# Whole kernel in raw Bass: gated cross-attention followed by a ternary-weight gated FFN, over five hand-synchronised engine streams

A Trainium2 kernel in raw Bass, reviewed for correctness before it was run.

## The reference

~~~python
import numpy as np
import jax
import jax.numpy as jnp
def _softmax(x, axis=-1):
    return jax.nn.softmax(x, axis=axis)
def _gelu(x):
    return jax.nn.gelu(x, approximate=True)
def _silu(x):
    return jax.nn.silu(x)
def _sigmoid(x):
    return jax.nn.sigmoid(x)
def _layernorm(x, axis=-1, eps=1e-05):
    m = jnp.mean(x, axis=axis, keepdims=True)
    v = jnp.var(x, axis=axis, keepdims=True)
    return (x - m) / jnp.sqrt(v + eps)
def _scatter_add(tgt, idx, src, axis=0):
    return tgt.at[idx].add(src)
def _segment_sum(src, seg, n):
    return jax.ops.segment_sum(src, seg, n)
kernel_name = 'mk_flamingo_gated_d1_seqx_r8_734b95'
def setup_inputs(seed: int=0):
    np.random.seed(seed)
    _w = jnp.asarray
    def _rec_inputs():
        import jax
        import jax.numpy as jnp
        _rk = jax.random.key(seed)
        x = -0.000125 + 0.9999 * jax.random.normal(jax.random.fold_in(_rk, 1), (8, 128, 256), jnp.float32)
        _lenS = 128 - jax.random.randint(jax.random.fold_in(_rk, 7), (8,), 0, max(1, 128 // 4) + 1, jnp.int32)
        _lenS2 = 128 - jax.random.randint(jax.random.fold_in(_rk, 8), (8,), 0, max(1, 128 // 4) + 1, jnp.int32)
        _ctx_2048P = jax.random.normal(jax.random.fold_in(_rk, 11), (8, 16, 256), jnp.float32)
        _ctx_2048c = jax.random.dirichlet(jax.random.fold_in(_rk, 511), 0.3 * jnp.ones((16,), jnp.float32), (8, 128))
        _ctx_2048t = jnp.einsum('bsk,bkd->bsd', _ctx_2048c, _ctx_2048P)
        _ctx_2048t = _ctx_2048t * jax.lax.rsqrt(jnp.mean(jnp.square(_ctx_2048t)) + 1e-12) * 0.953939
        ctx_2048 = -1.52775e-05 + 0.999936 * (_ctx_2048t + 0.3 * jax.random.normal(jax.random.fold_in(_rk, 611), (8, 128, 256), jnp.float32))
        _g = jax.random.normal(jax.random.fold_in(_rk, 9001), (2, 1), jnp.float32)
        _g = jnp.sign(_g) * jnp.maximum(jnp.abs(_g), 1.0) + (_g == 0) * 1.0
        g_xattn = _g[0]
        g_ffn = _g[1]
        return (x, ctx_2048, g_xattn, g_ffn)
    x, ctx_2048, g_xattn, g_ffn = _rec_inputs()
    def _L0_xattn_setup():
        import jax, jax.numpy as jnp
        import numpy as np
        B, D_IN, D_OUT, W = (16, 128, 128, 256)
        key = jax.random.key(seed)
        kq, kk, kv, kwq, kwk, kwv = jax.random.split(key, 6)
        scale = 1.0 / np.sqrt(D_IN).astype(np.float32)
        return {'Q': jax.random.normal(kq, (B, D_IN, W), jnp.float32), 'K': jax.random.normal(kk, (B, D_IN, W), jnp.float32), 'V': jax.random.normal(kv, (B, D_IN, W), jnp.float32), 'WQ': jax.random.normal(kwq, (D_OUT, D_IN), jnp.float32) * scale, 'WK': jax.random.normal(kwk, (D_OUT, D_IN), jnp.float32) * scale, 'WV': jax.random.normal(kwv, (D_OUT, D_IN), jnp.float32) * scale}
    _L0_xattn_all = _L0_xattn_setup()
    _L0_xattn_in = {k: v for k, v in _L0_xattn_all.items() if k in ('WQ', 'WK', 'WV')}
    del _L0_xattn_all
    def _L0_ffn_setup():
        import jax, jax.numpy as jnp
        import numpy as np
        EPS = 1e-05
        def rms_norm(x):
            return x * jax.lax.rsqrt(jnp.mean(x * x, axis=-1, keepdims=True) + EPS)
        def act_quant(x):
            scale = 127.0 / jnp.clip(jnp.max(jnp.abs(x), axis=-1, keepdims=True), 1e-05)
            q = jnp.clip(jnp.round(x * scale), -128.0, 127.0) / scale
            return x + jax.lax.stop_gradient(q - x)
        def weight_quant(w):
            scale = 1.0 / jnp.clip(jnp.mean(jnp.abs(w)), 1e-05)
            q = jnp.clip(jnp.round(w * scale), -1.0, 1.0) / scale
            return w + jax.lax.stop_gradient(q - w)
        def bitlinear158(x, w, b):
            xq = act_quant(rms_norm(x))
            wq = weight_quant(w)
            return jnp.einsum('bsd,od->bso', xq, wq) + b
        def layer_norm(x, g, b):
            mu = jnp.mean(x, axis=-1, keepdims=True)
            var = jnp.mean((x - mu) ** 2, axis=-1, keepdims=True)
            return (x - mu) * jax.lax.rsqrt(var + EPS) * g + b
        key = jax.random.key(seed)
        ks = jax.random.split(key, 3)
        d, inner = (256, 1024)
        x = jax.random.normal(ks[0], (4, 256, d), dtype=jnp.float32)
        w1 = jax.random.normal(ks[1], (inner, d), dtype=jnp.float32) * 0.02
        b1 = jnp.zeros((inner,), jnp.float32)
        ln_g = jnp.ones((inner,), jnp.float32)
        ln_b = jnp.zeros((inner,), jnp.float32)
        w2 = jax.random.normal(ks[2], (d, inner), dtype=jnp.float32) * 0.02
        b2 = jnp.zeros((d,), jnp.float32)
        return {'x': x, 'w1': w1, 'b1': b1, 'ln_g': ln_g, 'ln_b': ln_b, 'w2': w2, 'b2': b2}
    _L0_ffn_all = _L0_ffn_setup()
    _L0_ffn_in = {k: v for k, v in _L0_ffn_all.items() if k in ('w1', 'b1', 'ln_g', 'ln_b', 'w2', 'b2')}
    del _L0_ffn_all
    return {'x': x, 'ctx_2048': ctx_2048, 'g_xattn': g_xattn, 'g_ffn': g_ffn, 'L0_xattn_WQ': _L0_xattn_in['WQ'], 'L0_xattn_WK': _L0_xattn_in['WK'], 'L0_xattn_WV': _L0_xattn_in['WV'], 'L0_ffn_w1': _L0_ffn_in['w1'], 'L0_ffn_b1': _L0_ffn_in['b1'], 'L0_ffn_ln_g': _L0_ffn_in['ln_g'], 'L0_ffn_ln_b': _L0_ffn_in['ln_b'], 'L0_ffn_w2': _L0_ffn_in['w2'], 'L0_ffn_b2': _L0_ffn_in['b2']}
def reference(x, ctx_2048, g_xattn, g_ffn, L0_xattn_WQ, L0_xattn_WK, L0_xattn_WV, L0_ffn_w1, L0_ffn_b1, L0_ffn_ln_g, L0_ffn_ln_b, L0_ffn_w2, L0_ffn_b2):
    import jax
    import jax.numpy as jnp
    def _L0_xattn_ref(Q, K, V, WQ, WK, WV):
        import jax, jax.numpy as jnp
        import numpy as np
        B, D_IN, D_OUT, W = (16, 128, 128, 256)
        Qd = jnp.einsum('oi,bis->bos', WQ, Q)
        Kd = jnp.einsum('oi,bis->bos', WK, K)
        Vd = jnp.einsum('oi,bis->bos', WV, V)
        d_out = Qd.shape[1]
        seq = Qd.shape[2]
        scores = jnp.einsum('bos,bot->bst', Qd, Kd) / jnp.asarray(d_out, jnp.float32) ** 0.5
        idx = jnp.arange(seq)
        mask = jnp.where(idx[:, None] > idx[None, :], -jnp.inf, 0.0).astype(scores.dtype)
        scores = scores + mask
        p = jax.nn.softmax(scores, axis=1)
        return jnp.einsum('bos,bst->bot', Vd, p)
    def _L0_ffn_ref(x, w1, b1, ln_g, ln_b, w2, b2):
        import jax, jax.numpy as jnp
        import numpy as np
        EPS = 1e-05
        def rms_norm(x):
            return x * jax.lax.rsqrt(jnp.mean(x * x, axis=-1, keepdims=True) + EPS)
        def act_quant(x):
            scale = 127.0 / jnp.clip(jnp.max(jnp.abs(x), axis=-1, keepdims=True), 1e-05)
            q = jnp.clip(jnp.round(x * scale), -128.0, 127.0) / scale
            return x + jax.lax.stop_gradient(q - x)
        def weight_quant(w):
            scale = 1.0 / jnp.clip(jnp.mean(jnp.abs(w)), 1e-05)
            q = jnp.clip(jnp.round(w * scale), -1.0, 1.0) / scale
            return w + jax.lax.stop_gradient(q - w)
        def bitlinear158(x, w, b):
            xq = act_quant(rms_norm(x))
            wq = weight_quant(w)
            return jnp.einsum('bsd,od->bso', xq, wq) + b
        def layer_norm(x, g, b):
            mu = jnp.mean(x, axis=-1, keepdims=True)
            var = jnp.mean((x - mu) ** 2, axis=-1, keepdims=True)
            return (x - mu) * jax.lax.rsqrt(var + EPS) * g + b
        h = jax.nn.silu(bitlinear158(x, w1, b1))
        h = jax.nn.gelu(h, approximate=False)
        h = layer_norm(h, ln_g, ln_b)
        return bitlinear158(h, w2, b2)
    x = x + jnp.tanh(g_xattn[0]) * _L0_xattn_ref(_layernorm(x, axis=-1), ctx_2048, ctx_2048, L0_xattn_WQ, L0_xattn_WK, L0_xattn_WV)
    x = x + jnp.tanh(g_ffn[0]) * _L0_ffn_ref(_layernorm(x, axis=-1), L0_ffn_w1, L0_ffn_b1, L0_ffn_ln_g, L0_ffn_ln_b, L0_ffn_w2, L0_ffn_b2)
    return x
_drawn_inputs = setup_inputs
def setup_inputs(seed=0):
    import zlib
    import numpy as np
    out = dict(_drawn_inputs(seed))
    spreads = {'L0_ffn_b1': (0.0, 0.1),
     'L0_ffn_ln_g': (1.0, 0.2),
     'L0_ffn_ln_b': (0.0, 0.1),
     'L0_ffn_b2': (0.0, 0.1)}
    factors = {}
    for name, (base, spread) in spreads.items():
        noise = np.random.default_rng([zlib.crc32(name.encode()), seed]).standard_normal(out[name].shape)
        drawn = base * np.exp(spread * noise) if base else spread * noise
        out[name] = jnp.asarray(drawn.astype(out[name].dtype))
    for name, factor in factors.items():
        out[name] = (out[name] * factor).astype(out[name].dtype)
    return out
~~~

## The kernel

A first version; none has passed the check yet.

The kernel computes layer norm, cross-attention with a tanh gate, a second norm and a BitNet-style two-layer FFN for eight batches, with every intermediate kept in SBUF and all eight PSUM banks assigned by hand. WQ and WK are folded into one matrix, and the scores are built transposed so that the softmax runs along the free axis. Quantisation adds the constant `ROUND`, so that the low half of each fp32 word is the fp16 number 1536+q, which PE transposes and DVE turns into an exact bf16 integer. The first bias enters PSUM as a nine-row bf16 outer product, and batches run in two groups of four so that the second group's attention overlaps the first group's FFN.

~~~python
import concourse.bass as bass
from concourse import mybir
from contextlib import ExitStack
EPS = 1e-5
ROUND = 12609024.0
HALF_OFFSET = 1536.0
MASKED = -1e30
GROUPS = [[0, 1, 2, 3], [4, 5, 6, 7]]
def build(nc, x, ctx_in, g_xattn, g_ffn, WQ, WK, WV, w1, b1, ln_g, ln_b, w2, b2, out):
    f32, f16, bf16 = mybir.dt.float32, mybir.dt.float16, mybir.dt.bfloat16
    ALU, ACT, AX = mybir.AluOpType, mybir.ActivationFunctionType, mybir.AxisListType
    NB, P, W = x.shape
    F = w1.shape[0]
    NT = W // P
    NF = F // P
    HF = F // 2
    SCALE = float(P) ** -0.5
    NS = P + W
    with ExitStack() as ctx:
        def sb(name, shape, dt=f32):
            return ctx.enter_context(nc.sbuf_tensor(name, shape, dt))
        def pb(name, shape, dt=f32):
            return ctx.enter_context(nc.psum_tensor(name, shape, dt))
        def sem(name):
            return ctx.enter_context(nc.semaphore(name))
        xs = sb("xs", [P, NB, W])
        cs = sb("cs", [P, NB, W])
        wq_sb, wk_sb, wv_sb = sb("wq_sb", [P, P]), sb("wk_sb", [P, P]), sb("wv_sb", [P, P])
        w1_sb = sb("w1_sb", [P, NF, W])
        w2_sb = sb("w2_sb", [P, NT, F])
        lng = sb("lng", [P, F])
        lnb = sb("lnb", [P, F])
        b2_sb = sb("b2_sb", [P, W])
        gates = sb("gates", [P, 2])
        b1_row = sb("b1_row", [1, F])
        id32, id16, idbf = sb("id32", [P, P]), sb("id16", [P, P], f16), sb("idbf", [P, P], bf16)
        mask = sb("mask", [P, P], bf16)
        ones = sb("ones", [P, P])
        neg_half = sb("neg_half", [P, NB])
        m_sb = sb("m_sb", [P, P])
        wvT = sb("wvT", [P, P])
        w1T = sb("w1T", [P, NT, F], bf16)
        w2T = sb("w2T", [P, NF, W], bf16)
        b1_part = sb("b1_part", [1, 3, F], bf16)
        b1_rest = sb("b1_rest", [1, 2, F])
        b1_nine = sb("b1_nine", [9, F], bf16)
        tb2 = sb("tb2", [P, W])
        tg = sb("tg", [P, 2])
        wabs = sb("wabs", [P, 2])
        wmean = sb("wmean", [P, 2])
        wscale = sb("wscale", [P, 2])
        dq1 = sb("dq1", [P, 1])
        dq2 = sb("dq2", [P, 1])
        sq1 = sb("sq1", [P, 1])
        dq2g = sb("dq2g", [P, 1])
        bn0 = sb("bn0", [P, NB, 6])
        mv0 = sb("mv0", [P, NB, 2])
        ve0 = sb("ve0", [P, NB])
        rstd0 = sb("rstd0", [P, NB])
        xn = sb("xn", [P, NB, W])
        hs = sb("hs", [P, NB, W])
        vs = sb("vs", [P, NB, NT, P])
        nmax = sb("nmax", [P, NB, 2])
        nbias = sb("nbias", [P, NB, 2])
        den = sb("den", [P, NB, 2])
        rden = sb("rden", [P, NB, 2])
        p_sb = sb("p_sb", [P, NB, NS])
        pT = sb("pT", [P, 2, NS])
        x1 = sb("x1", [P, NB, W])
        bn1 = sb("bn1", [P, NB, 6])
        mv1 = sb("mv1", [P, NB, 2])
        ve1 = sb("ve1", [P, NB])
        c1 = sb("c1", [P, NB])
        xc = sb("xc", [P, NB, W])
        amax1 = sb("amax1", [P, NB])
        ymax1 = sb("ymax1", [P, NB])
        rec1 = sb("rec1", [P, NB])
        qs1 = sb("qs1", [P, NB])
        deq1 = sb("deq1", [P, NB])
        stot = sb("stot", [P, NB, 3])
        srest = sb("srest", [P, NB, 2, 3])
        snine = sb("snine", [P, NB, 3, 3], bf16)
        xqT = sb("xqT", [P, NB, NT, P], bf16)
        snT = sb("snT", [9, NB, P], bf16)
        h = sb("h", [P, NB, F])
        t_sb = sb("t_sb", [P, 2, F])
        junk = sb("junk", [P, 2, 2, F], bf16)
        hsum = sb("hsum", [P, NB])
        nmean = sb("nmean", [P, NB])
        mean2 = sb("mean2", [P, NB])
        hvar = sb("hvar", [P, NB])
        ve2 = sb("ve2", [P, NB])
        rstd2 = sb("rstd2", [P, NB])
        ysq = sb("ysq", [P, NB])
        ve3 = sb("ve3", [P, NB])
        rr = sb("rr", [P, NB])
        amax2 = sb("amax2", [P, NB])
        ymax2 = sb("ymax2", [P, NB])
        rec2 = sb("rec2", [P, NB])
        qs2 = sb("qs2", [P, NB])
        deq2 = sb("deq2", [P, NB])
        hqT = sb("hqT", [P, 2, NF, P], bf16)
        x1b = sb("x1b", [P, NB, W])
        o_sb = sb("o_sb", [P, NB, W])
        HV = pb("HV", [P, 512])
        SC = pb("SC", [P, 512])
        PT = pb("PT", [P, 512])
        OX = pb("OX", [P, 512])
        F1 = [pb("F1a", [P, HF]), pb("F1b", [P, HF])]
        HT = pb("HT", [P, F], f16)
        F2 = pb("F2", [P, 512])
        ox_q = OX[:, W:W + P].bitcast(f16)
        ox_s = OX[0:9, W + P:W + P + P // 2].bitcast(bf16)
        x_chunks = [(0, 1), (1, 2), (2, 4), (4, 8)]
        x_in = [sem(f"x_in{i}") for i in range(len(x_chunks))]
        c_in = [sem(f"c_in{i}") for i in range(len(x_chunks))]
        wqk_in, wv_in, w1_in, w2_in = sem("wqk_in"), sem("wv_in"), sem("w1_in"), sem("w2_in")
        lng_in, lnb_in, b2_in, gates_in, b1_in = sem("lng_in"), sem("lnb_in"), sem("b2_in"), sem("gates_in"), sem("b1_in")
        b1_nine_in, out_done = sem("b1_nine_in"), sem("out_done")
        consts = sem("consts")
        ID32, ONES, NEGHALF, ID16, IDBF, MASK = 2, 3, 4, 5, 6, 8
        m_ready, m_taken, wvT_ready, wvT_taken = sem("m_ready"), sem("m_taken"), sem("wvT_ready"), sem("wvT_taken")
        wabs_done, wsum_ready, wscale_done = sem("wabs_done"), sem("wsum_ready"), sem("wscale_done")
        w1q_done, w2q_done, w1T_ready, w1T_done, w2T_ready, w2T_done = (
            sem("w1q_done"), sem("w2q_done"), sem("w1T_ready"), sem("w1T_done"), sem("w2T_ready"), sem("w2T_done"))
        tanh_done, dq2_done, tb2_done, b1_part_done = sem("tanh_done"), sem("dq2_done"), sem("tb2_done"), sem("b1_part_done")
        mv0_done, xn_done = sem("mv0_done"), sem("xn_done")
        hv_ready = sem("hv_ready")
        hv_taken = sem("hv_taken")
        scores_ready, nbias_done, exp_done, rden_done = sem("scores_ready"), sem("nbias_done"), sem("exp_done"), sem("rden_done")
        p_done, pT_ready, pT_taken = sem("p_done"), sem("pT_ready"), sem("pT_taken")
        attn_ready, x1_done, mv1_done, c1_done, xc_done = (
            sem("attn_ready"), sem("x1_done"), sem("mv1_done"), sem("c1_done"), sem("xc_done"))
        qs1_done, deq1_done, stot_done, xq_done, snine_done = (
            sem("qs1_done"), sem("deq1_done"), sem("stot_done"), sem("xq_done"), sem("snine_done"))
        xqT_ready, xqT_taken = sem("xqT_ready"), sem("xqT_taken")
        f1_ready, silu_done, gelu_done, nmean_done, hvar_done, rstd2_done = (
            sem("f1_ready"), sem("silu_done"), sem("gelu_done"), sem("nmean_done"), sem("hvar_done"), sem("rstd2_done"))
        t_done, y_done, ysq_done, rr_done, qs2_done, deq2_done = (
            sem("t_done"), sem("y_done"), sem("ysq_done"), sem("rr_done"), sem("qs2_done"), sem("deq2_done"))
        hq_done, hqT_ready, hqT_taken, f2_ready, x1b_done, o_done = (
            sem("hq_done"), sem("hqT_ready"), sem("hqT_taken"), sem("f2_ready"), sem("x1b_done"), sem("o_done"))
        act_chain, dve_chain, pool_chain = sem("act_chain"), sem("dve_chain"), sem("pool_chain")
        def chunk_of(b):
            return next(i for i, (a, z) in enumerate(x_chunks) if a <= b < z)
        def chained(engine, chain):
            count = [0]
            def link(instruction):
                count[0] += 1
                instruction.then_inc(chain, 1)
                engine.wait_ge(chain, count[0])
            return link
        block = ctx.enter_context(nc.Block())
        @block.sync
        def _(sp):
            def batches(t, i):
                a, z = x_chunks[i]
                return t[a:z].rearrange("b p w -> p b w")
            def load_chunk(i):
                a, z = x_chunks[i]
                sp.dma_start(xs[:, a:z, :], batches(x, i)).then_inc(x_in[i], 16)
                sp.dma_start(cs[:, a:z, :], batches(ctx_in, i)).then_inc(c_in[i], 16)
            sp.dma_start(xs[:, 0:1, :], batches(x, 0)).then_inc(x_in[0], 16)
            sp.dma_start(wq_sb[:, :], WQ).then_inc(wqk_in, 16)
            sp.dma_start(wk_sb[:, :], WK).then_inc(wqk_in, 16)
            sp.dma_start(wv_sb[:, :], WV).then_inc(wv_in, 16)
            sp.dma_start(cs[:, 0:1, :], batches(ctx_in, 0)).then_inc(c_in[0], 16)
            load_chunk(1)
            sp.dma_start(w1_sb[:, :, :], w1.rearrange("(k p) d -> p k d", p=P)).then_inc(w1_in, 16)
            load_chunk(2)
            sp.dma_start(w2_sb[:, :, :], w2.rearrange("(k p) f -> p k f", p=P)).then_inc(w2_in, 16)
            load_chunk(3)
            sp.dma_start(lng[:, :], ln_g[None, :].broadcast_to((P, F))).then_inc(lng_in, 16)
            sp.dma_start(lnb[:, :], ln_b[None, :].broadcast_to((P, F))).then_inc(lnb_in, 16)
            sp.wait_ge(b1_part_done, 1)
            for j in range(3):
                sp.dma_start(b1_nine[3 * j:3 * j + 3, :], b1_part[0:1, :, :]).then_inc(b1_nine_in, 16)
            for b in range(NB):
                sp.wait_ge(o_done, b + 1)
                sp.dma_start(out[b], o_sb[:, b, :]).then_inc(out_done, 16)
            sp.wait_ge(out_done, 16 * NB)
        @block.gpsimd
        def _(pool):
            link = chained(pool, pool_chain)
            nc.gpsimd.memset(id32[:, :], 0.0).then_inc(consts, 1)
            pool.wait_ge(consts, 1)
            nc.gpsimd.affine_select(out=id32[:, :], in_=id32[:, :], compare_op=ALU.not_equal, fill=1.0, base=0,
                                    pattern=[[-1, P]], channel_multiplier=1).then_inc(consts, 1)
            nc.gpsimd.memset(ones[:, :], 1.0).then_inc(consts, 1)
            nc.gpsimd.memset(neg_half[:, :], -0.5).then_inc(consts, 1)
            pool.wait_ge(consts, ID32)
            nc.gpsimd.tensor_copy(id16[:, :], id32[:, :]).then_inc(consts, 1)
            nc.gpsimd.tensor_copy(idbf[:, :], id32[:, :]).then_inc(consts, 1)
            nc.gpsimd.memset(mask[:, :], 0.0).then_inc(consts, 1)
            pool.wait_ge(consts, MASK - 1)
            nc.gpsimd.affine_select(out=mask[:, :], in_=mask[:, :], compare_op=ALU.is_ge, fill=MASKED, base=0,
                                    pattern=[[-1, P]], channel_multiplier=1).then_inc(consts, 1)
            def x_norms():
                for a, z in x_chunks:
                    pool.wait_ge(mv0_done, z)
                    link(nc.gpsimd.tensor_scalar(ve0[:, a:z], mv0[:, a:z, 1], EPS, None, ALU.add))
                    link(nc.gpsimd.tensor_tensor(rstd0[:, a:z], ve0[:, a:z], neg_half[:, a:z], ALU.pow))
                    for b in range(a, z):
                        nc.gpsimd.tensor_scalar(xn[:, b, :], xs[:, b, :], mv0[:, b, 0:1], rstd0[:, b:b + 1],
                                                ALU.subtract, ALU.mult).then_inc(xn_done, 1)
                    yield
            def quantise_weight(w, i, loaded, done):
                pool.wait_ge(loaded, 16)
                pool.wait_ge(wscale_done, i + 1)
                link(nc.gpsimd.tensor_scalar(w, w, wscale[:, i:i + 1], ROUND, ALU.mult, ALU.add))
                nc.gpsimd.tensor_scalar(w, w, ROUND - 1.0, ROUND + 1.0, ALU.max, ALU.min).then_inc(done, 1)
            def normalise_p(b):
                pool.wait_ge(rden_done, b + 1)
                for i, (lo, hi) in enumerate(((0, P), (P, NS))):
                    nc.gpsimd.tensor_scalar(p_sb[:, b, lo:hi], p_sb[:, b, lo:hi], rden[:, b, i:i + 1], None,
                                            ALU.mult).then_inc(p_done, 1)
            def centre1(b):
                pool.wait_ge(mv1_done, b + 1)
                link(nc.gpsimd.tensor_scalar(ve1[:, b:b + 1], mv1[:, b, 1:2], 1.0 + EPS, EPS * EPS, ALU.mult, ALU.add))
                nc.gpsimd.tensor_tensor(c1[:, b:b + 1], ve1[:, b:b + 1], neg_half[:, 0:1], ALU.pow).then_inc(c1_done, 1)
                nc.gpsimd.tensor_scalar(xc[:, b, :], x1[:, b, :], mv1[:, b, 0:1], None, ALU.subtract).then_inc(xc_done, 1)
            def quantise1(b):
                pool.wait_ge(qs1_done, b + 1)
                nc.gpsimd.tensor_scalar(xc[:, b, :], xc[:, b, :], qs1[:, b:b + 1], ROUND, ALU.mult, ALU.add).then_inc(xq_done, 1)
                pool.wait_ge(stot_done, b + 1)
                link(nc.gpsimd.tensor_copy(snine[:, b, 0, :], stot[:, b, :]))
                link(nc.gpsimd.tensor_tensor(srest[:, b, 0, :], stot[:, b, :], snine[:, b, 0, :], ALU.subtract))
                link(nc.gpsimd.tensor_copy(snine[:, b, 1, :], srest[:, b, 0, :]))
                link(nc.gpsimd.tensor_tensor(srest[:, b, 1, :], srest[:, b, 0, :], snine[:, b, 1, :], ALU.subtract))
                nc.gpsimd.tensor_copy(snine[:, b, 2, :], srest[:, b, 1, :]).then_inc(snine_done, 1)
            def residual_bias(b):
                pool.wait_ge(tb2_done, 1)
                pool.wait_ge(x1_done, b + 1)
                nc.gpsimd.tensor_tensor(x1b[:, b, :], x1[:, b, :], tb2[:, :], ALU.add).then_inc(x1b_done, 1)
            def inverse_std2(b):
                pool.wait_ge(hvar_done, b + 1)
                link(nc.gpsimd.tensor_scalar(ve2[:, b:b + 1], hvar[:, b:b + 1], 1.0 / F, EPS, ALU.mult, ALU.add))
                nc.gpsimd.tensor_tensor(rstd2[:, b:b + 1], ve2[:, b:b + 1], neg_half[:, 0:1], ALU.pow).then_inc(rstd2_done, 1)
            def inverse_rms2(b):
                pool.wait_ge(ysq_done, b + 1)
                link(nc.gpsimd.tensor_scalar(ve3[:, b:b + 1], ysq[:, b:b + 1], 1.0 / F, EPS, ALU.mult, ALU.add))
                nc.gpsimd.tensor_tensor(rr[:, b:b + 1], ve3[:, b:b + 1], neg_half[:, 0:1], ALU.pow).then_inc(rr_done, 1)
            def quantise2(b):
                pool.wait_ge(qs2_done, b + 1)
                nc.gpsimd.tensor_scalar(h[:, b, :], h[:, b, :], qs2[:, b:b + 1], ROUND, ALU.mult, ALU.add).then_inc(hq_done, 1)
            norms = x_norms()
            next(norms)
            next(norms)
            next(norms)
            normalise_p(0)
            quantise_weight(w1_sb[:, :, :], 0, w1_in, w1q_done)
            next(norms)
            centre1(0)
            quantise1(0)
            for b in GROUPS[0][1:]:
                normalise_p(b)
                centre1(b)
                quantise1(b)
            quantise_weight(w2_sb[:, :, :], 1, w2_in, w2q_done)
            pool.wait_ge(b2_in, 16)
            pool.wait_ge(tanh_done, 1)
            nc.gpsimd.tensor_scalar(tb2[:, :], b2_sb[:, :], tg[:, 1:2], None, ALU.mult).then_inc(tb2_done, 1)
            for b in GROUPS[0]:
                residual_bias(b)
            for b in GROUPS[1]:
                c = b - 4
                inverse_std2(c)
                normalise_p(b)
                inverse_rms2(c)
                quantise2(c)
                centre1(b)
                quantise1(b)
                residual_bias(b)
            for b in GROUPS[1]:
                inverse_std2(b)
                inverse_rms2(b)
                quantise2(b)
        @block.scalar
        def _(act):
            link = chained(act, act_chain)
            act.dma_start(gates[:, 0:1], g_xattn[None, :].broadcast_to((P, 1))).then_inc(gates_in, 16)
            act.dma_start(gates[:, 1:2], g_ffn[None, :].broadcast_to((P, 1))).then_inc(gates_in, 16)
            act.dma_start(b1_row[:, :], b1[None, :]).then_inc(b1_in, 16)
            act.dma_start(b2_sb[:, :], b2[None, :].broadcast_to((P, W))).then_inc(b2_in, 16)
            act.wait_ge(gates_in, 32)
            nc.scalar.activation(tg[:, :], gates[:, :], ACT.Tanh).then_inc(tanh_done, 1)
            act.wait_ge(m_ready, 1)
            nc.scalar.activation(m_sb[:, :], OX[:, 0:P], ACT.Copy).then_inc(m_taken, 1)
            act.wait_ge(wvT_ready, 1)
            nc.scalar.activation(wvT[:, :], PT[:, 0:P], ACT.Copy).then_inc(wvT_taken, 1)
            def sum_abs(w, i, loaded):
                act.wait_ge(loaded, 16)
                nc.scalar.activation(h[:, 2 * i:2 * i + 2, :].rearrange("p a f -> p (a f)"), w, ACT.Abs, accum_out=wabs[:, i:i + 1]).then_inc(wabs_done, 1)
            def take_hv(b):
                act.wait_ge(hv_ready, b + 1)
                nc.scalar.activation(hs[:, b, :], HV[:, 0:W], ACT.Copy).then_inc(hv_taken, 1)
                nc.scalar.activation(vs[:, b, :, :].rearrange("p k o -> p (k o)"), HV[:, W:2 * W], ACT.Copy).then_inc(hv_taken, 1)
            def exponentials(b):
                act.wait_ge(nbias_done, b + 1)
                nc.scalar.activation(p_sb[:, b, 0:P], SC[:, 0:P], ACT.Exp, bias=nbias[:, b, 0:1], scale=SCALE,
                                     accum_out=den[:, b, 0:1]).then_inc(exp_done, 1)
                nc.scalar.activation(p_sb[:, b, P:NS], SC[:, P:NS], ACT.Exp, bias=nbias[:, b, 1:2], scale=SCALE,
                                     accum_out=den[:, b, 1:2]).then_inc(exp_done, 1)
            def take_pT(b):
                act.wait_ge(pT_ready, b + 1)
                if b >= 2:
                    act.wait_ge(attn_ready, b - 1)
                nc.scalar.activation(pT[:, b % 2, :], PT[:, 0:NS], ACT.Copy).then_inc(pT_taken, 1)
            def silu(b):
                for j in range(2):
                    act.wait_ge(f1_ready, 2 * b + j + 1)
                    act.wait_ge(deq1_done, b + 1)
                    nc.scalar.activation(h[:, b, j * HF:(j + 1) * HF], F1[j][:, :], ACT.Silu,
                                         scale=deq1[:, b:b + 1]).then_inc(silu_done, 1)
            def gelu(b):
                act.wait_ge(silu_done, 2 * (b + 1))
                nc.scalar.activation(h[:, b, :], h[:, b, :], ACT.Gelu, accum_out=hsum[:, b:b + 1]).then_inc(gelu_done, 1)
            def centred_squares(b):
                act.wait_ge(gelu_done, b + 1)
                nc.scalar.activation(nmean[:, b:b + 1], hsum[:, b:b + 1], ACT.Copy, scale=-1.0 / F).then_inc(nmean_done, 1)
                act.wait_ge(nmean_done, b + 1)
                if b >= 2:
                    act.wait_ge(hvar_done, b - 1)
                nc.scalar.activation(junk[:, 0, b % 2, :], h[:, b, :], ACT.Square, bias=nmean[:, b:b + 1],
                                     accum_out=hvar[:, b:b + 1]).then_inc(hvar_done, 1)
            def squares(b):
                act.wait_ge(y_done, b + 1)
                if b >= 2:
                    act.wait_ge(ysq_done, b - 1)
                nc.scalar.activation(junk[:, 1, b % 2, :], h[:, b, :], ACT.Square, accum_out=ysq[:, b:b + 1]).then_inc(ysq_done, 1)
            take_hv(0)
            sum_abs(w1_sb[:, :, :].rearrange("p k d -> p (k d)"), 0, w1_in)
            exponentials(0)
            take_hv(1)
            take_pT(0)
            sum_abs(w2_sb[:, :, :].rearrange("p k f -> p (k f)"), 1, w2_in)
            for b in GROUPS[0][1:]:
                exponentials(b)
                take_hv(b + 1)
                take_pT(b)
            for b in GROUPS[0]:
                silu(b)
            for b in GROUPS[0]:
                gelu(b)
                centred_squares(b)
            for b in GROUPS[1]:
                exponentials(b)
                if b + 1 < NB:
                    take_hv(b + 1)
                take_pT(b)
                squares(b - 4)
            for b in GROUPS[1]:
                silu(b)
            for b in GROUPS[1]:
                gelu(b)
                centred_squares(b)
            for b in GROUPS[1]:
                squares(b)
        @block.vector
        def _(dve):
            link = chained(dve, dve_chain)
            def x_stats(b):
                dve.wait_ge(x_in[chunk_of(b)], 16)
                link(nc.vector.bn_stats(bn0[:, b, :], xs[:, b, :]))
                nc.vector.bn_aggr(mv0[:, b, :], bn0[:, b, :]).then_inc(mv0_done, 1)
            def weight_scale(i):
                dve.wait_ge(wsum_ready, i + 1)
                link(nc.vector.tensor_scalar(wmean[:, i:i + 1], F2[:, i:i + 1], 1.0 / (F * W), 1e-5, ALU.mult, ALU.max))
                nc.vector.reciprocal(wscale[:, i:i + 1], wmean[:, i:i + 1]).then_inc(wscale_done, 1)
                dve.wait_ge(wscale_done, i + 1)
            def weight_factors():
                nc.vector.tensor_scalar(sq1[:, :], wscale[:, 0:1], 127.0, None, ALU.mult)
                link(nc.vector.tensor_scalar(dq1[:, :], wmean[:, 0:1], 1.0 / 127.0, None, ALU.mult))
            def take_w1T():
                for k in range(NT):
                    dve.wait_ge(w1T_ready, k + 1)
                    nc.vector.tensor_scalar(w1T[:, k, :], F1[k][:, :].bitcast(f16), HALF_OFFSET, None,
                                            ALU.subtract).then_inc(w1T_done, 1)
            def take_w2T():
                for k, bank in enumerate((HT[:, :], F2[:, :].bitcast(f16))):
                    dve.wait_ge(w2T_ready, k + 1)
                    nc.vector.tensor_scalar(w2T[:, k * NF // 2:(k + 1) * NF // 2, :].rearrange("p f d -> p (f d)"), bank, HALF_OFFSET, None,
                                            ALU.subtract).then_inc(w2T_done, 1)
            def bias_parts():
                dve.wait_ge(b1_in, 16)
                link(nc.vector.tensor_copy(b1_part[:, 0, :], b1_row[:, :]))
                link(nc.vector.tensor_tensor(b1_rest[:, 0, :], b1_row[:, :], b1_part[:, 0, :], ALU.subtract))
                link(nc.vector.tensor_copy(b1_part[:, 1, :], b1_rest[:, 0, :]))
                link(nc.vector.tensor_tensor(b1_rest[:, 1, :], b1_rest[:, 0, :], b1_part[:, 1, :], ALU.subtract))
                nc.vector.tensor_copy(b1_part[:, 2, :], b1_rest[:, 1, :]).then_inc(b1_part_done, 1)
            def score_max(b):
                dve.wait_ge(scores_ready, b + 1)
                nc.vector.tensor_reduce(nmax[:, b, 0:1], SC[:, 0:P], AX.X, ALU.max, negate=True)
                link(nc.vector.tensor_reduce(nmax[:, b, 1:2], SC[:, P:NS], AX.X, ALU.max, negate=True))
                nc.vector.tensor_scalar(nbias[:, b, :], nmax[:, b, :], SCALE, None, ALU.mult).then_inc(nbias_done, 1)
            def denominators(b):
                dve.wait_ge(exp_done, 2 * (b + 1))
                nc.vector.reciprocal(rden[:, b, :], den[:, b, :]).then_inc(rden_done, 1)
            def residual1(b):
                if b == 0:
                    dve.wait_ge(tanh_done, 1)
                dve.wait_ge(attn_ready, b + 1)
                nc.vector.scalar_tensor_tensor(x1[:, b, :], OX[:, 0:W], tg[:, 0:1], xs[:, b, :], ALU.mult,
                                               ALU.add).then_inc(x1_done, 1)
                dve.wait_ge(x1_done, b + 1)
                link(nc.vector.bn_stats(bn1[:, b, :], x1[:, b, :]))
                nc.vector.bn_aggr(mv1[:, b, :], bn1[:, b, :]).then_inc(mv1_done, 1)
            def scales1(b):
                dve.wait_ge(xc_done, b + 1)
                dve.wait_ge(c1_done, b + 1)
                one = slice(b, b + 1)
                link(nc.vector.tensor_reduce(amax1[:, one], xc[:, b, :], AX.X, ALU.max, apply_absolute_value=True))
                link(nc.vector.tensor_scalar(ymax1[:, one], amax1[:, one], c1[:, one], 1e-5, ALU.mult, ALU.max))
                link(nc.vector.reciprocal(rec1[:, one], ymax1[:, one]))
                nc.vector.tensor_scalar(qs1[:, one], rec1[:, one], 127.0, c1[:, one], ALU.mult, ALU.mult).then_inc(qs1_done, 1)
                nc.vector.tensor_scalar(deq1[:, one], ymax1[:, one], dq1[:, :], None, ALU.mult).then_inc(deq1_done, 1)
                nc.vector.tensor_scalar(stot[:, b, :], rec1[:, one].broadcast_to((P, 3)), sq1[:, :], None,
                                        ALU.mult).then_inc(stot_done, 1)
            def take_xqT(b):
                dve.wait_ge(xqT_ready, b + 1)
                nc.vector.tensor_scalar(xqT[:, b, :, :].rearrange("p k r -> p (k r)"), ox_q, HALF_OFFSET, None, ALU.subtract).then_inc(xqT_taken, 1)
                nc.vector.tensor_copy(snT[:, b, :], ox_s).then_inc(xqT_taken, 1)
            def gain(b):
                if b == 0:
                    dve.wait_ge(lng_in, 16)
                dve.wait_ge(nmean_done, b + 1)
                nc.vector.scalar_tensor_tensor(t_sb[:, b % 2, :], h[:, b, :], nmean[:, b:b + 1], lng[:, :], ALU.add,
                                               ALU.mult).then_inc(t_done, 1)
            def shift(b):
                if b == 0:
                    dve.wait_ge(lnb_in, 16)
                dve.wait_ge(rstd2_done, b + 1)
                dve.wait_ge(t_done, b + 1)
                nc.vector.scalar_tensor_tensor(h[:, b, :], t_sb[:, b % 2, :], rstd2[:, b:b + 1], lnb[:, :], ALU.mult,
                                               ALU.add).then_inc(y_done, 1)
            def abs_max2(b):
                dve.wait_ge(y_done, b + 1)
                link(nc.vector.tensor_reduce(amax2[:, b:b + 1], h[:, b, :], AX.X, ALU.max, apply_absolute_value=True))
            def scales2(b):
                one = slice(b, b + 1)
                dve.wait_ge(rr_done, b + 1)
                link(nc.vector.tensor_scalar(ymax2[:, one], amax2[:, one], rr[:, one], 1e-5, ALU.mult, ALU.max))
                link(nc.vector.reciprocal(rec2[:, one], ymax2[:, one]))
                nc.vector.tensor_scalar(qs2[:, one], rec2[:, one], 127.0, rr[:, one], ALU.mult, ALU.mult).then_inc(qs2_done, 1)
                nc.vector.tensor_scalar(deq2[:, one], ymax2[:, one], dq2g[:, :], None, ALU.mult).then_inc(deq2_done, 1)
            def take_hqT(b):
                dve.wait_ge(hqT_ready, b + 1)
                if b >= 2:
                    dve.wait_ge(f2_ready, b - 1)
                nc.vector.tensor_scalar(hqT[:, b % 2, :, :].rearrange("p k r -> p (k r)"), HT[:, :], HALF_OFFSET, None, ALU.subtract).then_inc(hqT_taken, 1)
            def output(b):
                dve.wait_ge(f2_ready, b + 1)
                dve.wait_ge(x1b_done, b + 1)
                dve.wait_ge(deq2_done, b + 1)
                nc.vector.scalar_tensor_tensor(o_sb[:, b, :], F2[:, 0:W], deq2[:, b:b + 1], x1b[:, b, :], ALU.mult,
                                               ALU.add).then_inc(o_done, 1)
            for b in range(4):
                x_stats(b)
            score_max(0)
            bias_parts()
            denominators(0)
            weight_scale(0)
            weight_factors()
            for b in range(4, 8):
                x_stats(b)
            residual1(0)
            scales1(0)
            take_xqT(0)
            for b in GROUPS[0][1:]:
                score_max(b)
                denominators(b)
                if b == 1:
                    take_w1T()
                residual1(b)
                scales1(b)
                take_xqT(b)
            weight_scale(1)
            dve.wait_ge(tanh_done, 1)
            link(nc.vector.tensor_scalar(dq2[:, :], wmean[:, 1:2], 1.0 / 127.0, None, ALU.mult))
            link(nc.vector.tensor_scalar(dq2g[:, :], dq2[:, :], tg[:, 1:2], None, ALU.mult))
            take_w2T()
            for b in GROUPS[1]:
                c = b - 4
                score_max(b)
                gain(c)
                denominators(b)
                shift(c)
                abs_max2(c)
                scales2(c)
                residual1(b)
                scales1(b)
                take_hqT(c)
                take_xqT(b)
                output(c)
            gain(4)
            for b in GROUPS[1]:
                shift(b)
                abs_max2(b)
                if b + 1 < NB:
                    gain(b + 1)
                scales2(b)
                take_hqT(b)
                output(b)
        @block.tensor
        def _(pe):
            pe.wait_ge(wqk_in, 32)
            nc.tensor.matmul(OX[:, 0:P], wq_sb[:, :], wk_sb[:, :], start=True, stop=True).then_inc(m_ready, 1)
            pe.wait_ge(wv_in, 16)
            pe.wait_ge(consts, ID32)
            nc.tensor.transpose(PT[:, 0:P], wv_sb[:, :], id32[:, :]).then_inc(wvT_ready, 1)
            def project(b):
                pe.wait_ge(c_in[chunk_of(b)], 16)
                pe.wait_ge(xn_done, b + 1)
                if b == 0:
                    pe.wait_ge(m_taken, 1)
                    pe.wait_ge(wvT_taken, 1)
                else:
                    pe.wait_ge(hv_taken, 2 * b)
                nc.tensor.matmul(HV[:, 0:W], m_sb[:, :], xn[:, b, :], start=True, stop=True)
                for k in range(NT):
                    last = nc.tensor.matmul(HV[:, W + k * P:W + (k + 1) * P], cs[:, b, k * P:(k + 1) * P], wvT[:, :],
                                            start=True, stop=True)
                last.then_inc(hv_ready, 1)
            def scores(b):
                pe.wait_ge(hv_taken, 2 * b + 1)
                if b == 0:
                    pe.wait_ge(consts, MASK)
                else:
                    pe.wait_ge(exp_done, 2 * b)
                nc.tensor.matmul(SC[:, 0:P], cs[:, b, 0:P], hs[:, b, 0:P], start=True, stop=False)
                nc.tensor.matmul(SC[:, 0:P], idbf[:, :], mask[:, :], start=False, stop=True)
                nc.tensor.matmul(SC[:, P:NS], cs[:, b, P:W], hs[:, b, :], start=True, stop=True)
                nc.tensor.matmul(SC[:, 2 * P:NS], idbf[:, :], mask[:, :], start=False, stop=True,
                                 skip_group_check=True).then_inc(scores_ready, 1)
            def transpose_p(b):
                if b == 0:
                    pe.wait_ge(wvT_taken, 1)
                else:
                    pe.wait_ge(pT_taken, b)
                for i in range(3):
                    pe.wait_ge(p_done, 2 * b + min(i, 1) + 1)
                    last = nc.tensor.transpose(PT[:, i * P:(i + 1) * P], p_sb[:, b, i * P:(i + 1) * P], id32[:, :])
                last.then_inc(pT_ready, 1)
            def attend(b):
                pe.wait_ge(pT_taken, b + 1)
                pe.wait_ge(hv_taken, 2 * b + 2)
                if b == 0:
                    pe.wait_ge(m_taken, 1)
                else:
                    pe.wait_ge(xqT_taken, 2 * b)
                nc.tensor.matmul(OX[:, 0:W], vs[:, b, 0, :], pT[:, b % 2, 0:W], start=True, stop=True)
                nc.tensor.matmul(OX[:, P:W], vs[:, b, 1, :], pT[:, b % 2, W:NS], start=False, stop=True,
                                 skip_group_check=True).then_inc(attn_ready, 1)
            def transpose_xq(b):
                pe.wait_ge(xq_done, b + 1)
                if b == 0:
                    pe.wait_ge(consts, IDBF)
                halves = xc[:, b, :].bitcast(f16).rearrange("p (w two) -> p w two", two=2)
                for k in range(NT):
                    nc.tensor.transpose(ox_q[:, k * P:(k + 1) * P], halves[:, k * P:(k + 1) * P, 0], id16[:, :])
                pe.wait_ge(snine_done, b + 1)
                nc.tensor.transpose(ox_s, snine[:, b, :, :].rearrange("p a c -> p (a c)"), idbf[:, :]).then_inc(xqT_ready, 1)
            def sum_weight(i):
                pe.wait_ge(wabs_done, i + 1)
                if i:
                    pe.wait_ge(wscale_done, i)
                pe.wait_ge(consts, ONES)
                nc.tensor.matmul(F2[:, i:i + 1], ones[:, :], wabs[:, i:i + 1], start=True, stop=True).then_inc(wsum_ready, 1)
            def transpose_w1():
                pe.wait_ge(w1q_done, 1)
                halves = w1_sb[:, :, :].bitcast(f16).rearrange("p k (w two) -> p k w two", two=2)
                for d in range(NT):
                    bank = F1[d][:, :].bitcast(f16)
                    for k in range(NF):
                        last = nc.tensor.transpose(bank[:, k * P:(k + 1) * P], halves[:, k, d * P:(d + 1) * P, 0], id16[:, :])
                    last.then_inc(w1T_ready, 1)
            def transpose_w2():
                pe.wait_ge(w2q_done, 1)
                pe.wait_ge(wscale_done, 2)
                halves = w2_sb[:, :, :].bitcast(f16).rearrange("p k (f two) -> p k f two", two=2)
                for k, bank in enumerate((HT[:, :], F2[:, :].bitcast(f16))):
                    for f in range(NF // 2):
                        for d in range(NT):
                            fb = k * NF // 2 + f
                            last = nc.tensor.transpose(bank[:, (f * NT + d) * P:(f * NT + d + 1) * P],
                                                       halves[:, d, fb * P:(fb + 1) * P, 0], id16[:, :])
                    last.then_inc(w2T_ready, 1)
            def feed1(b):
                pe.wait_ge(xqT_taken, 2 * (b + 1))
                if b == 0:
                    pe.wait_ge(b1_nine_in, 48)
                    pe.wait_ge(w1T_done, 2)
                for j in range(2):
                    if b >= 1:
                        pe.wait_ge(silu_done, 2 * b - 1 + j)
                    cols = slice(j * HF, (j + 1) * HF)
                    for k in range(NT):
                        nc.tensor.matmul(F1[j][:, :], xqT[:, b, k, :], w1T[:, k, cols], start=(k == 0), stop=False)
                    nc.tensor.matmul(F1[j][:, :], snT[:, b, :], b1_nine[:, cols], start=False, stop=True).then_inc(f1_ready, 1)
            def transpose_hq(b):
                pe.wait_ge(hq_done, b + 1)
                if b == 0:
                    pe.wait_ge(w2T_done, 1)
                else:
                    pe.wait_ge(hqT_taken, b)
                halves = h[:, b, :].bitcast(f16).rearrange("p (f two) -> p f two", two=2)
                for k in range(NF):
                    last = nc.tensor.transpose(HT[:, k * P:(k + 1) * P], halves[:, k * P:(k + 1) * P, 0], id16[:, :])
                last.then_inc(hqT_ready, 1)
            def feed2(b):
                pe.wait_ge(hqT_taken, b + 1)
                if b == 0:
                    pe.wait_ge(w2T_done, 2)
                else:
                    pe.wait_ge(o_done, b)
                for k in range(NF):
                    last = nc.tensor.matmul(F2[:, 0:W], hqT[:, b % 2, k, :], w2T[:, k, :], start=(k == 0), stop=(k == NF - 1))
                last.then_inc(f2_ready, 1)
            project(0)
            scores(0)
            project(1)
            sum_weight(0)
            transpose_p(0)
            attend(0)
            for b in GROUPS[0][1:]:
                scores(b)
                if b == 1:
                    sum_weight(1)
                    transpose_xq(0)
                    transpose_w1()
                project(b + 1)
                transpose_p(b)
                attend(b)
                transpose_xq(b)
            for b in GROUPS[0]:
                feed1(b)
            transpose_w2()
            for b in GROUPS[1]:
                c = b - 4
                scores(b)
                if b + 1 < NB:
                    project(b + 1)
                transpose_p(b)
                attend(b)
                transpose_hq(c)
                transpose_xq(b)
                feed2(c)
            for b in GROUPS[1]:
                feed1(b)
            for b in GROUPS[1]:
                transpose_hq(b)
                feed2(b)
_INS = ["x", "ctx_2048", "g_xattn", "g_ffn", "L0_xattn_WQ", "L0_xattn_WK", "L0_xattn_WV", "L0_ffn_w1", "L0_ffn_b1",
        "L0_ffn_ln_g", "L0_ffn_ln_b", "L0_ffn_w2", "L0_ffn_b2"]
def kernel(**inputs):
    import numpy as np
    import concourse.bacc as bacc
    from concourse.bass_utils import run_bass_kernel_spmd as run
    nc = bacc.Bacc("TRN2", target_bir_lowering=False, num_devices=1)
    arrays, args = {}, []
    for name in _INS:
        a = np.ascontiguousarray(inputs[name])
        arrays[f"in_{name}"] = a
        args.append(nc.dram_tensor(f"in_{name}", a.shape, mybir.dt.from_np(a.dtype), kind="ExternalInput").ap())
    out = nc.dram_tensor("out", arrays["in_x"].shape, mybir.dt.float32, kind="ExternalOutput").ap()
    build(nc, *args, out)
    r = run(nc, [arrays], core_ids=[0])
    return r.results[0]["out"]
~~~

## The check

The check is the build for the chip, then a run in the instruction-level simulator with its race detector on. The run must end, and the outputs must be finite and agree with the reference within bounds. The ways it can end:

A. it passes
B. a data race: two accesses to the same memory (SBUF, PSUM or DRAM) that nothing orders, a PSUM bank conflict among them
C. a semaphore race: a wait that different increments can meet, or an increment or clear that is not ordered with a wait and can change what the wait sees
D. deadlock or hang: instructions wait on each other for ever, whether the build finds the cycle, the simulator stops, or the run times out
E. NaN or inf turns up in an output or on the way
F. wrong values: finite, but they differ from the reference by more than the check allows
G. a read of memory that was never written or still holds another tile's data, or an access out of bounds
H. the build refuses the kernel: no space, an operand or instruction that the hardware rules do not allow, or a check of the builder such as low-precision accumulation
I. the chip stops the program with an error

## The review, before the run

**Space.** The large SBUF tensors sum to 208168 bytes per partition. The small ones, padded to 32 bytes, add about 2.2 KB, for roughly 210400 bytes against about 208 KiB usable. It fits, narrowly. PSUM is eight tensors of exactly one 2 KiB bank.

**PSUM banks.**
- HV: `project(b)` waits `hv_taken, 2 * b`, so both ACT copies of b-1 are done.
- SC: DVE reads, then `nbias_done`, then ACT reads. The next `scores` waits `exp_done, 2 * b`.
- PT: the first use is closed by `wvT_taken`, later ones by `pT_taken, b`.
- OX: `attend(b)` waits `xqT_taken, 2 * b`. `transpose_xq(b)` writes the same bank DVE reads in `residual1(b)`. The order is residual1, mv1_done, centre1, scales1, qs1_done, quantise1, xq_done, so it is safe.
- F1: w1 transposes are drained by `w1T_done, 2`. Reuse waits `silu_done, 2 * b - 1 + j`, which is the count after (b-1, j).
- HT and F2: weight sums are drained by `wscale_done, 2`, w2 transposes by `w2T_done`, then by `hqT_taken, b` and `o_done, b`.

**Written bits.** In `scores` the third matmul's start clears the bank's bits, but group 0:P is already complete and its data stays. The mask on 2P:NS then lands on bits just set. `attend` has the same form, and each F1 group starts at k==0.

**SBUF reuse.**
- `pT[b % 2]` waits `attn_ready, b - 1`; `hqT[b % 2]` waits `f2_ready, b - 1`.
- `junk` waits on `hvar_done` or `ysq_done`; `t_sb` is separated by the `y_done` wait.
- `h` also receives the `sum_abs` output. The later `silu` follows PE work that waited on `wabs_done`.
- `shift` overwrites `h` only after `rstd2_done`, hence after `hvar_done`. `quantise2` follows `qs2_done`, which follows both `ysq_done` and the abs-max.
- Same-engine dependent steps use `link`, a wait on their own semaphore, or a chain through another engine, as `quantise1` does through `qs1_done`. A few leave one instruction unlinked and rely on in-order completion of the next linked one (`nmax`, `sq1`).

**Semaphores.** DMA semaphores with several increments are waited only at their full total: 32 for `wqk_in` and `gates_in`, 48 for `b1_nine_in`, 128 for `out_done`. Every other semaphore has one producing engine. `consts` reaches ID32=2, ONES=3, IDBF=6 and MASK=8 as the code issues them.

**Deadlock.** The doubtful chain is batch 1. PE reaches `transpose_xq(0)` only after `sum_weight(1)`, which needs ACT's second `sum_abs`. That follows `take_pT(0)` and does not need `exponentials(1)`, so DVE's `take_xqT(0)` and `score_max(1)` proceed. In group 1, `squares(c)` follows `take_pT(b)`, whose input comes from `normalise_p(b)` before `inverse_rms2(c)`. The tail needs `squares(4)` after all four gelus, and those depend only on feed1. No cycle was found.

**Numerics.** ROUND is 0x4B406600 and 0x6600 is fp16 1536 with spacing 1, so q in ±127 survives. Additions round to even. `ve1 = var*(1+EPS)+EPS²` is the exact merge of layer norm and RMS norm. Rows 3j+c of `b1_nine` pair scale part j with bias part c, as `snine` flattens. The mask keeps s ≤ t, the diagonal always survives, and masked exponentials are zero. Isolated rounding flips move the output by about 1e-3 or less.

**Uninitialised reads.** All nine rows of `b1_nine`, all 384 PT columns and all snine parts are written before use. The fp16 transposes read only the low halves.

**Least trust.** Builder acceptance: `b1_nine[3 * j:3 * j + 3, :]` is [3,1024] and is fed from `b1_part[0:1, :, :]`, which is [1,3,1024]. The element counts agree but the ranks do not. Pool `tensor_tensor` with `ALU.pow` and the small SBUF margin come next.

Chances: A 59%, B 6%, C 2%, D 3%, E 2%, F 9%, G 2%, H 16%, I 1%.

Forecast: A

## The result

The version passed the check.

## Why

The run passed. No earlier try and no run with a part left out is shown, so the reasons below come from reading the code. The slips named are not run.

**OX.** This bank carries `m`, the attention output and the quantised transposes. DVE reads columns 0:W in `residual1(b)`, and PE later writes columns from W on in the same bank. No single wait names that pair. The order comes from a chain: `x1_done`, `mv1_done`, `xc_done`, `qs1_done`, `xq_done`, then PE's `pe.wait_ge(xq_done, b + 1)`. The way back is `pe.wait_ge(xqT_taken, 2 * b)` in `attend`, which covers both DVE copies of batch b-1. A count of `2 * b - 1` would by itself leave the `snT` copy of batch b-1 uncovered. In this code `attend(b)` also waits on `pT_taken, b + 1`, whose chain runs through `score_max(b)`, which DVE issues after `take_xqT(b-1)`.

**Partial groups in one bank.** In `scores`, the third matmul starts a new group in SC. By the Trainium skill's page "PSUM — Partial Sum Buffer", a start clears written-bits over the bank and leaves the data. Columns 0:P are already complete by then. The mask matmul lands on 2P:NS, whose bits the third matmul has just set. On the chip, moving the third matmul between the first two would make the first mask overwrite its scores.

**Batch 1 order.** Three engines interlock here:
- PE runs `scores(1)`, `sum_weight(1)`, `transpose_xq(0)`.
- DVE runs `take_xqT(0)`, then `score_max(1)`.
- ACT runs `take_pT(0)`, the second `sum_abs`, then `exponentials(1)`.

`sum_weight(1)` waits on `wabs_done`, and ACT supplies it before `exponentials(1)`. With those two ACT steps swapped, ACT would wait for `nbias_done`. DVE would be at `take_xqT(0)` waiting for PE, and PE would be at `sum_weight(1)` waiting for ACT. That is a deadlock.

**F2 and HT.** F2 first holds the weight sums; both banks then hold w2 transposes and after that FFN work. `if i:` with `pe.wait_ge(wscale_done, i)` keeps the second sum out of F2 until the first is read. `transpose_w2` waits for `wscale_done, 2`. `feed2(0)` waits for `w2T_done, 2`, and `transpose_hq(0)` needs only the first of the two, because HT is drained first.

**Two-slot buffers.** `pT[:, b % 2, :]` is rewritten at b after `attn_ready` reaches b-1, meaning `attend(b-2)` is complete. `hqT` follows the same count on `f2_ready`.

**Integer trick.** 12609024 is 0xC06600, so its fp32 word is 0x4B406600. The low half, 0x6600, is fp16 1536. For q from -127 to 127 the half reads 1409 to 1663, inside 1024–2048, where fp16 spacing is 1. Subtracting 1536 gives an integer that bf16 holds exactly.

**Bias.** `deq1` times `stot` is 1 up to rounding, so the nine-row product returns b1 after the Silu scale. Flattened row 3a+c of `snine` is scale part a, and row 3j+c of `b1_nine` is bias part c. The nine products therefore sum to scale times bias.

**Build.** The tensors of 256 bytes or more come to 208128 bytes per partition, 40 less than the review's figure, and the small ones padded to 32 bytes add 2272, which gives 210400. The build accepted the total. It also accepted the [3, 1024] destination fed from a [1, 3, 1024] source, and `ALU.pow` on Pool.

The evidence does not give the error margin, the number of rounding flips, or whether each wait is necessary.

## On a chip

The Trainium skill's page "ScalarE: Activation LUTs" says table results are not fp32-exact, and here errors from Silu and Gelu pass through a rounding step. The hang rule for Vector instructions whose two SBUF inputs start in different quadrants is not met, since by the code those operands all start at partition 0. Nothing shown covers Pool's `pow` on silicon.

## The review in hindsight

The review was right. The deciding step was following each of the eight PSUM banks from last reader to next writer with counts, together with the batch 1 chain, where it saw that the second `sum_abs` "does not need `exponentials(1)`".

Its place of least trust was builder acceptance of the b1_nine copy. The element counts matched, as it noted, and the build took the copy. The 16% on H rested on that copy, on `ALU.pow` and on the SBUF margin. The printed code could not settle the first two; for the third it gives the sum of the tensors, but not what else the allocator might reserve.

One real weakness is "Isolated rounding flips move the output by about 1e-3 or less". No calculation stands behind that figure, and the pass does not confirm it.

## What to carry to other kernels

When one PSUM bank serves several purposes, list its uses in order and find, for each handover, the wait or chain of waits from the last reader to the next writer. Check that the count covers every increment of the earlier trip that belongs to that bank. For start flags, check that a new start in a bank falls only after other groups there on the same 32-partition quadrants are complete, since it clears their bits. Where several engines interleave batches, write the code order of each engine side by side at the first mixed trip and look for a cycle.
